# A change to a kernel

A Trainium2 kernel in raw Bass. Each change is traced through the code before it is run; then its result is given, and at the end why.

## The inputs

From the reference program:

~~~python
kernel_name = 'mk_xattn_seq_d4_seqx_r4_e2b37e'
~~~

The reference program's inputs, by name, type and shape:

~~~text
x: float32 [2, 1024, 256]
ctx_1024: float32 [2, 77, 256]
itok_BxS_0_255: int32 [2, 1024]
mask_Bx1x1xS2_if1: int32 [2, 1, 1, 77]
L0_xattn_w_qkv: float32 [256, 768]
L0_xattn_b_qkv: float32 [768]
L0_xattn_w_ckv: float32 [256, 512]
L0_xattn_b_ckv: float32 [512]
L0_xattn_g1: float32 [256]
L0_xattn_be1: float32 [256]
L0_xattn_g2: float32 [256]
L0_xattn_be2: float32 [256]
L0_xattn_gf: float32 [256]
L0_xattn_bf: float32 [256]
L0_xattn_w1: float32 [256, 1024]
L0_xattn_b1: float32 [1024]
L0_xattn_w2: float32 [1024, 256]
L0_xattn_b2: float32 [256]
L1_xattn_Wq: float32 [3, 256, 256]
L1_xattn_bq: float32 [3, 256]
L1_xattn_Wk: float32 [3, 256, 256]
L1_xattn_bk: float32 [3, 256]
L1_xattn_Wv: float32 [3, 256, 256]
L1_xattn_bv: float32 [3, 256]
L1_xattn_gamma: float32 [3, 256]
L1_xattn_beta: float32 [3, 256]
L1_xattn_Wff: float32 [3, 256, 256]
L1_xattn_bff: float32 [3, 256]
L2_xattn_gamma_q: float32 [256]
L2_xattn_gamma_kv: float32 [256]
L2_xattn_Wq: float32 [256, 256]
L2_xattn_Wk: float32 [256, 256]
L2_xattn_Wv: float32 [256, 256]
L2_xattn_Wo: float32 [256, 256]
L3_xattn_wv: float32 [16, 16]
L3_xattn_wk: float32 [16, 16]
L3_xattn_wq: float32 [16, 16]
L3_xattn_w_out: float32 [256, 256]
L3_xattn_b_out: float32 [256]
L3_xattn_g1: float32 [256]
L3_xattn_beta1: float32 [256]
L3_xattn_w_ff1: float32 [256, 1024]
L3_xattn_b_ff1: float32 [1024]
L3_xattn_w_ff2: float32 [1024, 256]
L3_xattn_b_ff2: float32 [256]
L3_xattn_g2: float32 [256]
L3_xattn_beta2: float32 [256]
~~~

## The kernel

This version passes the check below. Parts that the changes do not touch are left out, as marked.

~~~python
from contextlib import ExitStack
import concourse.bass as bass
from concourse import mybir
F32 = mybir.dt.float32
F32R = mybir.dt.float32r
BF16 = mybir.dt.bfloat16
I32 = mybir.dt.int32
ALU = mybir.AluOpType
ACT = mybir.ActivationFunctionType
AX = mybir.AxisListType
ds = bass.ds
B, T, D, F, SC = 2, 1024, 256, 1024, 77
P = 128
TOK = B * T
NT = TOK // P
TB = T // P
CH = 512
NC = TOK // CH
KT = D // P
# ... lines 20 to 22 left out
COLS = {"L0q": 0, "L0k": 2, "L0c": 4, "L0f": 6, "L1q": 14, "L1k": 20, "L3f": 26, "g1": 34, "be1": 36,
# ... lines 24 to 27 left out
NEG3_ROUND = -9.972771014849226e+19
# ... lines 29 to 34 left out
class LoadSems:
    def __init__(self, s):
        (self.x, self.w0, self.w1a, self.w1b, self.w1c, self.w2, self.w3, self.ctx, self.masks, self.cleared,
         self.out) = s[0:11]
        self.x_chunks = s[11:15]
class NormSems:
    def __init__(self, s):
        self.step, self.var_ready, self.std_ready, self.scale_ready, self.normed, self.weighted, self.finished = s
class TurnSems:
    def __init__(self, s):
        self.turned, self.taken = s
class SquareSems:
    def __init__(self, s):
        self.product2, self.taken2 = s
class FeedForwardSems:
    def __init__(self, s):
        self.hid_product, self.hid_ready, self.hid_high, self.hid_split, self.hid_used, self.added, \
            self.x_high, self.x_split = s
class SplitSems:
    def __init__(self, s):
        self.w_high, self.w_low = s
class ProjectSems:
    def __init__(self, s):
        self.product, self.evacuated, self.split, self.step, self.v_product, self.v_taken, self.v_ready = s[0:7]
        self.stored, self.v_stored, self.first_part = s[7:11], s[11:15], s[15]
class AttentionSems:
    def __init__(self, s):
        (self.s_ready, self.p_ready, self.gated, self.pv_tile, self.copied, self.chunk_ready, self.chunk_free,
         self.max_ready, self.max_split, self.cleared, self.summed, self.denominated, self.tile_summed,
         self.denominators_copied, self.first_rows) = s[0:15]
        self.loaded = s[15:22]
        self.rows_sent = s[22:25]
class WindowSems:
    def __init__(self, s):
        (self.ctx_moments, self.ctx_rooted, self.ctx_scaled, self.ctx_turned, self.ctx_taken, self.kv_product,
# ... lines 70 to 75 stand in the diff
class ContextSems:
    def __init__(self, s):
        self.key_product, self.keys_ready, self.value_product, self.values_ready, self.zeros_found = s
class LayerSems:
    def __init__(self, s):
        (self.turned, self.taken, self.f_product, self.f_taken, self.split, self.v_product, self.v_taken,
         self.v_ready, self.encoded, self.keyed, self.diagonal, self.scored, self.centred, self.raised, self.summed,
         self.weighed, self.p_turned, self.p_taken, self.valued, self.added) = s[0:20]
        self.stored, self.v_stored = s[20:24], s[24:28]
class FeatureItem:
    def __init__(self, mms, n, func, bias, reverse, dst):
        self.mms, self.n, self.func, self.bias, self.reverse, self.dst = mms, n, func, bias, reverse, dst
class ValueItem:
    def __init__(self, mms, p, row, g, dst):
        self.mms, self.p, self.row, self.g, self.dst = mms, p, row, g, dst
class KeyTile:
    def __init__(self, c, kind, j, diag, q0, first, last, index):
        self.c, self.kind, self.j, self.diag, self.q0 = c, kind, j, diag, q0
        self.first, self.last, self.index = first, last, index
class Attention:
    def __init__(self, dh, n, ctx, self_keys, causal, window, scale, masked, query_mask):
        self.dh, self.n, self.ctx, self.self, self.causal = dh, n, ctx, self_keys, causal
        self.window, self.scale, self.masked, self.query_mask = window, scale, masked, query_mask
class LayerItems:
    def __init__(self, features, values):
        self.features, self.values = features, values
class Weights:
    def __init__(self, qkv=None, ckv=None, w1=None, w2=None, out=None, bd=None):
        self.qkv, self.ckv, self.w1, self.w2, self.out, self.bd = qkv, ckv, w1, w2, out, bd
# ... lines 105 to 107 left out
def program(nc, ctx, a, out):
    def sb(name, shape, dt=F32):
        return ctx.enter_context(nc.sbuf_tensor(name, shape, dt))
    def lasting(prefix, n):
        return [ctx.enter_context(nc.semaphore(f"{prefix}_{i}")) for i in range(n)]
    sets = [[ctx.enter_context(nc.semaphore(f"set{r}_{i}")) for i in range(SEMAPHORES)] for r in range(3)]
    taken = {}
    def sems(stage, kind, count):
        n = taken.get(stage, 0)
        taken[stage] = n + count
        assert taken[stage] <= SEMAPHORES
        return kind(sets[stage % 3][n:n + count])
    def dram(name, shape, dt):
        return nc.dram_tensor(name, shape, dt, kind="Internal").ap()
    X = sb("x_res", [P, NT, D])
    Y = sb("y_tok", [P, NT * D])
    XT = sb("x_feat", [P, NT * D])
    WA = sb("w_even", [P, 6656])
    WB = sb("w_odd", [P, 4096])
    RA = sb("rows_even", [P, len(ROWS_L3) + 1, D])
    RB = sb("rows_odd", [P, len(ROWS_L1), D])
    STK = sb("stacks", [P, 2, 8192], F32R)
    VS = sb("v_group", [P, 2, 1152])
# ... lines 131 to 133 left out
    MB = sb("mask_rows", [P, TOK], BF16)
    COL = sb("cols", [P, NCOLS])
    CTXN = sb("ctx_tok", [P, B, D])
    CTXT = sb("ctx_feat", [P, KT, B * SC])
    ID = sb("ident", [P, P])
# ... lines 139 to 150 left out
    RS = sb("rstd", [P, NT])
# ... lines 152 to 155 left out
    MP = sb("neg_max_parts", [32, 3, 3, P], BF16)
# ... lines 157 to 160 left out
    KB = sb("key_bias", [P, NT])
    QM = sb("query_mask", [P, NT])
    KSUM = sb("key_sum", [P, NT])
    MI = sb("mask_int", [P, B * SC + B], I32)
# ... lines 165 to 167 left out
    PS = ctx.enter_context(nc.psum_tensor("banks", [P, 8, CH], F32))
    X2 = X[:, :, :].rearrange("p t d -> p (t d)")
    Y3 = Y[:, :].rearrange("p (t d) -> p t d", d=D)
    XTF = XT[:, :].rearrange("p (k n) -> p k n", k=KT)
# ... lines 172 to 178 left out
    V16 = dram("v16", (B, 4, P, 9, 128), F32)
# ... lines 180 to 182 left out
    def next_stage(e, who):
# ... lines 184 to 186 left out
        if who == "gpsimd":
            for sem in sets[(stages[who] - 1) % 3][0:taken.get(stages[who] - 1, 0)]:
                e.sem_clear(sem)
    def need(e, sem, value):
        if not (isinstance(value, int) and value <= 0):
            e.wait_ge(sem, value)
# ... lines 193 to 198 left out
    W3 = Weights(w1=wview(WA, 0, KT, F), w2=wview(WA, 2048, F // P, D), out=wview(WA, 4096, KT, D),
                         bd=[WA[:, 4608 + 128 * j:4608 + 128 * (j + 1)] for j in range(5)])
# ... lines 201 to 216 left out
    def load_more(e):
        for w, name in ((W0.w1, "w1"), (W0.w2, "w2")):
            e.dma_start(w, kp(a[name])).then_inc(ld.w1c, 16)
        e.dma_start(RB[:, :, :], a["rows1"].partition_broadcast(P)).then_inc(ld.w1a, 16)
# ... lines 221 to 227 left out
    def load_block3(e):
# ... lines 229 to 231 left out
        e.wait_ge(ld.cleared, 1)
        for j, n in enumerate("qkv"):
            for h in range(8):
                e.dma_start(W3.bd[j][16 * h:16 * h + 16, 16 * h:16 * h + 16], a["w3" + n]).then_inc(ld.w3, 16)
        e.dma_start(MI[:, 0:B * SC], a["mask"].rearrange("b s -> (b s)").partition_broadcast(P)).then_inc(ld.w3, 16)
        e.dma_start(MI[0:SC, B * SC:B * SC + B], a["mask"].rearrange("b s -> s b"), allow_slow_non_contiguous=True).then_inc(ld.w3, 16)
# ... lines 238 to 263 left out
    def ln(stage):
        return sems(stage, NormSems, 7)
# ... lines 266 to 269 left out
    def ln_steps(e, s, src, mode, eps, add=None, weighted=None, arrived=None):
        def statistics(c):
# ... lines 272 to 288 left out
            elif mode == "unbiased":
                e.tensor_scalar(VE[:, v], var, D / (D - 1.0), None, ALU.mult).then_inc(s.var_ready, 1)
            else:
                e.tensor_scalar(VE[:, v], var, eps, None, ALU.add).then_inc(s.var_ready, 1)
        def scales(c):
# ... lines 294 to 303 left out
            e.scalar_tensor_tensor(NB[:, v], MV[:, v, 0], -1.0, RS[:, v], ALU.mult, ALU.mult).then_inc(s.scale_ready, 1)
# ... lines 305 to 308 left out
    def ln_vector(e, s, src, mode, eps, add=None, weighted=None, arrived=None):
# ... lines 310 to 334 left out
    def ln_scalar(e, s, src, dst, mode, tn=None, cols=None):
# ... lines 336 to 342 left out
    def turn_chunk(e, s, c, src, ready=None):
# ... lines 344 to 351 left out
    def take_turned(e, s, c, cols=None):
        for k in range(KT):
            n = 2 * c + k
            scale, bias = cols or (None, None)
            e.wait_ge(s.turned, n + 1)
            e.activation(XTF[:, k, c * CH:(c + 1) * CH], PS[:, 4 + n % 4, :], ACT.Identity,
                         scale=1.0 if scale is None else COL[:, scale + k:scale + k + 1],
                         bias=0.0 if bias is None else COL[:, bias + k:bias + k + 1]).then_inc(s.taken, 1)
    def turn_tensor(e, s, src, ready=None):
        for c in range(NC):
            turn_chunk(e, s, c, src, ready)
    def turn_scalar(e, s, cols=None):
        for c in range(NC):
            take_turned(e, s, c, cols)
    def turn_square_tensor(e, tn, sq, w, src, ready=None):
# ... lines 367 to 372 left out
    def tokens(src3):
        return lambda t, k: src3[:, t, k * P:(k + 1) * P]
    def turn_ctx_tensor(e, s, src, ready=None, value=1):
# ... lines 376 to 403 left out
    def project_tensor(e, s, sections):
        for is_feature, it, i in in_order(sections):
            if is_feature:
                need(e, s.split, i - 3)
                for j, (l, r) in enumerate(it.mms):
                    m = e.matmul(PS[0:P, i % 4, 0:it.n], l, r, start=(j == 0), stop=(j == len(it.mms) - 1))
                m.then_inc(s.product, 1)
            else:
                need(e, s.v_taken, i - 3)
                for sl, mms in it.mms:
                    for j, (l, r) in enumerate(mms):
                        m = e.matmul(PS[0:it.p, 4 + i % 4, sl], l, r, start=(j == 0), stop=(j == len(mms) - 1))
                m.then_inc(s.v_product, 1)
    def project_scalar(e, s, sections, parts):
        for is_feature, it, i in in_order(sections):
            if not is_feature:
                continue
            e.wait_ge(s.product, i + 1)
            need(e, s.split, i - 1)
            e.activation(RBUF[:, i % 2, 0:it.n], PS[:, i % 4, 0:it.n], it.func, bias=it.bias).then_inc(s.evacuated, 1)
            if i >= 4:
                e.wait_ge(s.stored[i % 4], 16 * (i // 4))
            e.activation(part(parts, it, i, 0), PS[:, i % 4, 0:it.n], it.func, bias=it.bias).then_inc(s.first_part, 1)
    def project_vector(e, s, sections, parts, relu):
# ... lines 428 to 453 left out
        for is_feature, it, i in in_order(sections):
# ... lines 455 to 460 left out
            if parts == 3:
                p2, p3 = (part(parts, it, i, k) for k in (1, 2))
# ... lines 463 to 467 left out
    def project_sync(e, s, sections, parts, relu, A):
# ... lines 469 to 487 left out
        for number, (is_feature, it, i) in enumerate(in_order(sections)):
# ... lines 489 to 505 left out
    def project(stage):
        return sems(stage, ProjectSems, 16)
    def q_items(b, w, off, dst, bias, func, diag=False):
        its = []
        for half in range(T // CH):
            c = b * (T // CH) + half
            for m in range(KT):
                if diag:
                    mms = [(w, XTF[:, m, c * CH:(c + 1) * CH])]
                else:
                    mms = [(w[:, k, off + m * P:off + (m + 1) * P], XTF[:, k, c * CH:(c + 1) * CH]) for k in range(KT)]
                its.append(FeatureItem(
                    mms=mms, n=CH, func=func, bias=0.0 if bias is None else COL[:, bias + m:bias + m + 1],
                    reverse=dst is k3_dst, dst=dst(b, m)[:, :, half * CH:(half + 1) * CH]))
        return its
    def c_items(w, off, dst, bias, func, diag=False):
        its = []
        for m in range(KT):
            if diag:
                mms = [(w, CTXT[:, m, :])]
            else:
                mms = [(w[:, k, off + m * P:off + (m + 1) * P], CTXT[:, k, :]) for k in range(KT)]
            its.append(FeatureItem(
                mms=mms, n=B * SC, func=func, bias=0.0 if bias is None else COL[:, bias + m:bias + m + 1],
                reverse=dst is c3_dst, dst=dst(m)))
        return its
    q3_dst = lambda b, m: Q3[b * 2 + m].rearrange("k d h n -> (d h) k n")
    k3_dst = lambda b, m: K3[b * 2 + m].rearrange("k d h n -> (d h) k n")
    c3_dst = lambda m: C3[:, :, :, m].rearrange("k d h b n -> (d h) k (b n)")
# ... lines 535 to 537 left out
    def v_items(b, w, off, rowv, dst, ngroup, tile0):
        its = []
        for t in range(b * TB, (b + 1) * TB):
            mms = [(XTF[:, k, t * P:(t + 1) * P], w[:, k, off:off + D]) for k in range(KT)]
# ... lines 542 to 544 left out
    def vc_items(w, off, rowv, dst, ngroup, diag=False):
        its = []
        for b in range(B):
            lhs = [CTXT[:, k, b * SC:(b + 1) * SC] for k in range(KT)]
            if diag:
                mms = [(slice(k * P, (k + 1) * P), [(lhs[k], w)]) for k in range(KT)]
            else:
                mms = [(slice(0, D), [(lhs[k], w[:, k, off:off + D]) for k in range(KT)])]
            its.append(ValueItem(mms=mms, p=SC, row=rowv, g=ngroup,
                                       dst=dst[b, :, 0:SC, 0, :].rearrange("g p w -> p g w")))
        return its
    def attention(stage, dh, groups, ctx_keys=False, self_keys=False, causal=False, window=False, scale=1.0,
                  masked=False, query_mask=False, constants_kept=False, norm=None):
        A = Attention(dh=dh, n=groups, ctx=ctx_keys, self_keys=self_keys, causal=causal, window=window, scale=scale,
                            masked=masked, query_mask=query_mask)
        A.sums = dh == 64 and self_keys
        A.s = sems(stage, AttentionSems, 25)
        A.nh = 4 if dh == 16 else 2
        A.slots = (3 if self_keys else 7) if dh == 16 else (2 if self_keys else 3)
        A.turn = 3
        A.loop = False
        A.ahead = 1 if self_keys else 2
        A.pairs = A.nh // 2
        A.tiles = []
        for c in range(2):
# ... lines 570 to 572 left out
            for i, (kind, j) in enumerate(keys):
                diag = causal and kind == "self" and j >= 4 * c
                A.tiles.append(KeyTile(c=c, kind=kind, j=j, diag=diag, q0=P * (j - 4 * c) if diag else 0,
                                               first=i == 0, last=i == len(keys) - 1, index=len(A.tiles)))
        A.nt = len(A.tiles)
        A.nt0 = sum(t.c == 0 for t in A.tiles)
        A.steps = A.nt * A.pairs
        A.chunks = []
# ... lines 581 to 588 left out
        A.halved = self_keys and dh == 64
        A.norm = norm
        A.halves = [[i for i, (kind, h, of, _) in enumerate(A.chunks)
                     if (kind == "ctx" or of[0][0] < TB // 2) == (c == 0)] for c in range(2)]
        A.outs = ("E",) if dh == 16 else ("D", "E")
        A.parts = 3 if dh == 16 else 2
        A.work = [order(A, r) for r in range(-1, A.n + 1)]
        q_loads, kv_loads = (3, 4 * (ctx_keys + self_keys)) if dh == 16 else (3, 4)
        A.loads = q_loads + kv_loads * self_keys
        if dh == 64 and self_keys:
            A.loads = 4
        A.first_loads = (4 if dh == 16 else 7) * (not self_keys) + 4 * (dh == 64 and self_keys)
        A.constants_kept = constants_kept
        A.first_in_front = dh == 64
# ... lines 603 to 646 left out
        turn = sum(count(k + 1) for k in range(A.turn)) if A.loop else 0
# ... lines 648 to 672 left out
    STK1 = STK[:, :, :].rearrange("p u n -> p (u n)")
    VS1 = VS[:, :, :].rearrange("p u n -> p (u n)")
# ... lines 675 to 698 left out
    def load_group(e, A, g, u, pieces=(0, 1, 2, 3), cols=slice(0, T)):
# ... lines 700 to 733 left out
    def load_context(e, A, piece):
        sem = A.s.loaded[0]
        if piece == 3:
            V = V16 if A.dh == 16 else V64
            e.dma_start(VS1[0:SC, 0:A.n * P].rearrange("p (g w) -> p g w", g=A.n),
                        V.rearrange("b g p t w -> p (b g) t w")[0:SC, :, 0, :]).then_inc(sem, 16)
        elif A.dh == 16:
            k = slot16(A, 0)[1]
            row = sum(16 * (k1 - k0) for k0, k1 in K_RUNS[:piece])
            k0, k1 = K_RUNS[piece]
            e.dma_start(k[row:row + 16 * (k1 - k0), :, 0:SC],
                        C3[k0:k1].rearrange("k d h m b n -> (k d) (h m b) n")).then_inc(sem, 16)
        else:
            ka, kb = (x.bitcast(F32) for x in slot64(A, 0)[2:])
            dst, part = [(ka[0:64], 0), (ka[64:P], 0), (kb[0:64], 1)][piece]
            for b in range(B):
                e.dma_start(dst[:, 4 * b:4 * b + 4, 0:SC],
                            C2[part, :, b].rearrange("(h d) n -> d h n", d=64)).then_inc(sem, 16)
    LOAD_PIECES = 4
    def load_first(e, A, piece):
        load_group(e, A, 0, 0, (piece,))
# ... lines 755 to 809 left out
    def clear_slots(e, A):
        s = A.s
        if A.ctx:
            for u in range(A.slots if A.self else 1):
                fill(e, V_SLOTS[u][:, 0:P] if A.self else VS1[:, 0:A.n * P], 0.0)
        for u in range(0 if A.constants_kept else A.slots):
            if A.dh == 16:
                if A.self or u == 0:
                    k = slot16(A, u)[1]
                    fill(e, k[:, :, 0:P], 0.0)
                    fill(e, k[K16:K16 + M_ROWS, :, 0:SC], 1.0)
                if A.self:
                    fill(e, k[K16:K16 + M_ROWS, :, P:P + T], 1.0)
            else:
                qa, qb, ka, kb = (x.bitcast(F32) for x in slot64(A, u))
                fill(e, qb[64:96, :, :], 0.0)
                if A.self or u == 0:
                    if A.ctx:
                        fill(e, ka[:, :, :], 0.0)
                        fill(e, kb[0:64, :, :], 0.0)
                    fill(e, kb[64:96, :, :], 0.0)
                    fill(e, kb[64:66, :, 0:T if A.self else SC], 1.0)
        e.drain().then_inc(s.cleared, 1)
# ... lines 833 to 1234 left out
        scale, bias = cols or (None, None)
# ... lines 1236 to 1567 left out
    def context_tensor(e, s):
# ... lines 1569 to 1575 left out
        for b in range(B):
            for j in range(3):
                cols = slice(64 * j, 64 * j + P)
                o = PS[0:KROWS, 4 + b, j * P:(j + 1) * P]
                for k in range(KT):
                    e.matmul(o, REP[:, k, b, KROWS * j:KROWS * (j + 1)], W1[0]["v"][:, k, cols], start=k == 0, stop=False,
                             skip_group_check=True)
# ... lines 1583 to 1625 left out
        def add(table, key, use=True):
            if use:
                table[key] = len(table)
# ... lines 1629 to 1651 left out
    def layer_tensor(e, s, nm, l, front, items, A):
        turns, features, values = layer_numbers(front)
        depth = 1 if front else 2
        def turn(kind, c, src):
            for k in range(KT):
                n = turns[kind, c, k]
                need(e, s.taken, n - 1)
                for j in range(4):
                    m = e.transpose(PS[:, 2 + n % 2, j * P:(j + 1) * P], src[:, 4 * c + j, k * P:(k + 1) * P], ID[:, :])
                m.then_inc(s.turned, 1)
        def turn_mask(c):
# ... lines 1663 to 1665 left out
            for j in range(4):
                m = e.matmul(PS[:, 2 + n % 2, j * P:(j + 1) * P], ONEB[:, :], DK[:, j, :], start=True, stop=True,
                             skip_group_check=True)
# ... lines 1669 to 1765 left out
    def layer_scalar(e, s, nm, l, front):
        turns, features, values = layer_numbers(front)
        norm = -1 if front else 1
        def take(kind, c, cols=None):
            for k in range(KT):
                n = turns[kind, c, k]
                e.wait_ge(s.turned, n + 1)
                scale, bias = cols or (None, None)
                e.activation(XTF[:, k, c * CH:(c + 1) * CH], PS[:, 2 + n % 2, :], ACT.Identity,
                             scale=1.0 if scale is None else COL[:, scale + k:scale + k + 1],
                             bias=0.0 if bias is None else COL[:, bias + k:bias + k + 1]).then_inc(s.taken, 1)
        def take_mask(c):
            n = turns["mask", c, 0]
            e.wait_ge(s.turned, n + 1)
            e.activation(MB[:, c * CH:(c + 1) * CH], PS[:, 2 + n % 2, :], ACT.Copy).then_inc(s.taken, 1)
# ... lines 1781 to 1786 left out
        def take_projected(c, j):
# ... lines 1788 to 1793 left out
            if i >= 4:
                e.wait_ge(s.stored[i % 4], 16 * (i // 4))
            e.activation(LPART[i % 4][:, 0, :], PS[:, n % 2, :], ACT.Relu, bias=bias).then_inc(s.f_taken, 1)
        def raise_to(t):
            e.wait_ge(s.centred, t + 1)
            p = PROB[t % 2][:, 0:4 * SC]
            e.activation(p, p, ACT.Exp, scale=0.125).then_inc(s.raised, 1)
# ... lines 1801 to 1838 left out
    def layer_vector(e, s, nm, l, front, items, A):
# ... lines 1840 to 1849 left out
        def centre(t):
# ... lines 1851 to 1855 left out
            e.tensor_tensor(PROB[t % 2][:, 0:4 * SC].rearrange("p (h n) -> p h n", h=4), o,
                            MX[:, 0:4].unsqueeze(2).broadcast_to([P, 4, SC]), ALU.subtract).then_inc(s.centred, 1)
        def total(t):
# ... lines 1859 to 1864 left out
            e.tensor_scalar(weight(t), rec, QM[:, t:t + 1], None, ALU.mult).then_inc(s.summed, 1)
        def add(t):
            e.wait_ge(s.valued, t + 1)
            e.tensor_tensor(X[:, t, :], X[:, t, :], PS[:, 7, 0:D], ALU.add).then_inc(s.added, 1)
        def leaky(c, p):
# ... lines 1870 to 1872 left out
            e.wait_ge(s.v_product, n + 1)
            e.tensor_tensor(y, value_bank(front, n).rearrange("p (t d) -> p t d", t=2),
                            row(RB, ROWS_L1, f"bff{l}").unsqueeze(1).broadcast_to([P, 2, D]), ALU.add).then_inc(s.v_taken, 1)
# ... lines 1876 to 1888 left out
        def split(c, j):
            i = 4 * c + j
            e.wait_ge(s.f_taken, features["f", c, j] + 1)
            e.tensor_tensor(LPART[i % 4][:, 1, :], LBUF[:, i % 2, :], LPART[i % 4][:, 0, :].bitcast(F32), ALU.subtract)\
                .then_inc(s.split, 1)
        def value(c, j):
            n, i = values["v", c, j], 4 * c + j
            e.wait_ge(s.v_product, n + 1)
            if i >= 4:
                e.wait_ge(s.v_stored[i % 4], 16 * (i // 4))
            e.tensor_tensor(LVAL[i % 4], value_bank(front, n)[:, 0:D], items.values[c][j].row, ALU.add).then_inc(s.v_taken, 1)
# ... lines 1900 to 1912 left out
        for t in range(0 if front else 4, LSTEPS):
            c, i = divmod(t, 4)
            ok = lambda d: 0 <= c + d < NC
            if t == FIRST_PASS:
                e.memset(MXP[:, :], LOWEST)
                e.wait_ge(s.taken, turns["mask", 1, 0] + 1)
# ... lines 1919 to 1952 left out
    def layer_gpsimd(e, s, nm, l, front, A):
        turns, features, values = layer_numbers(front)
        norm = -1 if front else 1
        def weigh(t):
# ... lines 1957 to 1959 left out
            e.tensor_tensor(p, p, w, ALU.mult).then_inc(s.weighed, 1)
# ... lines 1961 to 1976 left out
        if not front:
            e.drain().then_inc(A.s.cleared, 1)
        for t in range(0 if front else 4, LSTEPS):
# ... lines 1980 to 1985 left out
            if front and t == 8:
                e.drain().then_inc(A.s.cleared, 1)
# ... lines 1988 to 1992 left out
            for n in weighed_now:
                e.wait_ge(nm.normed, n + 1)
                e.tensor_tensor(four(X, n), four(Y3, n), wide(row(RB, ROWS_L1, f"gamma{l}")), ALU.mult).then_inc(nm.weighted, 1)
    def layer_sync(e, s, items, A):
        for c in range(NC):
            for j in range(4):
                i = 4 * c + j
                if i == 8:
                    for u in range(4):
                        e.wait_ge(s.v_stored[u], 32)
                    e.wait_ge(A.s.cleared, 1)
                    load_group(e, A, 0, 0, (3,))
                e.wait_ge(s.split, i + 1)
                e.dma_start(items.features[c][j].dst, LPART[i % 4].bitcast(F32)).then_inc(s.stored[j], 16)
                e.wait_ge(s.v_ready, i + 1)
                e.dma_start(items.values[c][j].dst, LVAL[i % 4].rearrange("p (g w) -> p g w", g=2)).then_inc(s.v_stored[j], 16)
                if c in (1, 2) and j > 0:
                    if j == 1:
                        e.wait_ge(s.stored[0], 16 * c + 16)
                        e.wait_ge(s.stored[2], 16 * c)
                        e.wait_ge(A.s.cleared, 1)
                    load_group(e, A, 0, 0, (j - 1,), slice((c - 1) * CH, c * CH))
        send_first_rows(e, A, 0)
        for u in range(4):
            e.wait_ge(s.stored[u], 16 * NC)
            e.wait_ge(s.v_stored[u], 16 * NC)
    EPS_RMS, EPS_DEN = 1.1920929e-07, 1e-06
    UNITS = NT // 2
# ... lines 2021 to 2027 stand in the diff
    XU = XT[:, 0:1024].rearrange("p (s k n) -> p s k n", s=2, k=KT)
# ... lines 2029 to 2035 stand in the diff
    SW, WT = (OT[:, 2 * NH3 * i:2 * NH3 * (i + 1)] for i in range(2))
    WN = OT[:, 4 * NH3:8 * NH3].rearrange("p (s n) -> p s n", s=2)
    DEN = OT[:, 8 * NH3:8 * NH3 + 32].rearrange("p (t h) -> p t h", t=2)
# ... lines 2039 to 2042 left out
    def window_prepare_gpsimd(e):
        e.wait_ge(ld.w3, 16 * W3_LOADS)
        e.tensor_tensor(CTXG[0:SC], CTXN[0:SC, :, :], gkv[0:SC, :].unsqueeze(1).broadcast_to([SC, B, D]), ALU.mult)
        for j in range(2):
            e.tensor_copy(W3.bd[3 + j].rearrange("p (d h) -> p d h", h=8), W3.bd[j].rearrange("p (h d) -> p d h", h=8))
    def window_prepare_scalar(e, hot):
        e.wait_ge(ld.w2, 64)
        for k in range(KT):
            e.activation(WQ[:, k, :].rearrange("p (f h d) -> p f h d", f=KT, h=8), by_head(W2["q"][:, k, :]), ACT.Identity,
                         scale=COL[:, COLS["gq"] + k:COLS["gq"] + k + 1])
        e.wait_ge(ld.masks, 16)
        for j in range(NEAR):
            e.activation(HOT[0:SC, j, :], IDX[0:SC, :], ACT.Square, bias=SHIFT[0:SC, j:j + 1]).then_inc(hot.squared, 1)
# ... lines 2056 to 2062 stand in the diff
                for k in range(KT):
                    m = e.transpose(PS[:, 4, k * D + i * P:k * D + (i + 1) * P], X[:, 2 * u + i, k * P:(k + 1) * P], ID[:, :])
            m.then_inc(s.turned, 1)
        def queries(u):
            e.wait_ge(s.taken, u + 1)
            need(e, s.q_taken, u)
            for i in range(2):
                for k in range(KT):
                    m = e.matmul(PS[:, 5, i * D:(i + 1) * D], XU[:, u % 2, k, i * P:(i + 1) * P], WQ[:, k, :],
                                 start=k == 0, stop=k == KT - 1, skip_group_check=True)
            m.then_inc(s.q_product, 1)
        def gather(t, near, cols, done):
            for j in range(NEAR):
                for part in (KV_H, KV_L):
                    m = e.matmul(near[:, j, :], HOT[0:SC, j, t * P:(t + 1) * P], part[0:SC, t // TB, cols],
                                 start=part is KV_H, stop=part is KV_L, skip_group_check=True)
            m.then_inc(done, 1)
        def gather_keys(t):
            need(e, s.k_used, t)
            gather(t, K_NEAR, slice(0, D), s.k_gathered)
        def gather_values(t):
            need(e, s.v_taken, t)
            gather(t, V_NEAR, slice(D, 2 * D), s.v_gathered)
        def turn_back(u):
            e.wait_ge(s.summed, 2 * u + 2)
# ... lines 2088 to 2094 stand in the diff
            need(e, s.added, u)
            for i in range(2):
                for k in range(KT):
# ... lines 2098 to 2103 stand in the diff
        m.then_inc(s.ctx_turned, 1)
        turn(0)
        e.wait_ge(s.ctx_taken, 1)
        for b in range(B):
            for k in range(KT):
                e.matmul(PS[0:SC, b, 0:D], CTXGT[:, k, b * SC:(b + 1) * SC], by_head(W2["k"][:, k, :]),
                         start=k == 0, stop=k == KT - 1, skip_group_check=True)
            for k in range(KT):
                m = e.matmul(PS[0:SC, b, D:2 * D], CTXGT[:, k, b * SC:(b + 1) * SC], W2["v"][:, k, :],
                             start=k == 0, stop=k == KT - 1, skip_group_check=True)
# ... lines 2114 to 2139 stand in the diff
            e.activation(XU[:, u % 2], PS[:, 4, :].rearrange("p (k n) -> p k n", k=KT), ACT.Copy).then_inc(s.taken, 1)
        def root(c):
            e.wait_ge(s.moments, c + 1)
            e.activation(SD[:, 4 * c:4 * c + 4], VE[:, 4 * c:4 * c + 4], ACT.Sqrt, scale=16.0).then_inc(s.rooted, 1)
        def take_queries(u):
            e.wait_ge(s.q_product, u + 1)
            e.wait_ge(s.scaled, u // 2 + 1)
            need(e, s.k_used, 2 * u - 2)
            for i in range(2):
                m = e.activation(QU[:, u % 2, i, :], PS[:, 5, i * D:(i + 1) * D], ACT.Identity,
                                 scale=RS[:, 2 * u + i:2 * u + i + 1])
            m.then_inc(s.q_taken, 1)
        def take_values(t):
            e.wait_ge(s.v_gathered, t + 1)
            need(e, s.summed, t - 3)
            e.activation(VN[:, t // 2 % 2, t % 2], V_NEAR, ACT.Copy).then_inc(s.v_taken, 1)
        def take_back(u):
            e.wait_ge(s.o_turned, u + 1)
            need(e, s.o_product, u - 1)
            e.activation(OU[:, u % 2], PS[:, 6, :].rearrange("p (k n) -> p k n", k=KT), ACT.Copy).then_inc(s.o_taken, 1)
        e.wait_ge(s.ctx_turned, 1)
        e.activation(CTXGT.rearrange("p k (b n) -> p k b n", b=B),
                     PS[:, 6, :].rearrange("p (k b n) -> p k b n", k=KT, b=B)[:, :, :, 0:SC], ACT.Copy).then_inc(s.ctx_taken, 1)
# ... lines 2163 to 2167 left out
        e.wait_ge(s.ctx_scaled, 1)
        for b in range(B):
            e.activation(KV_H[0:SC, b, :], PS[0:SC, b, :], ACT.Identity, scale=RS[0:SC, 8 + b:9 + b])
            m = e.activation(KV_F[0:SC, b, :], PS[0:SC, b, :], ACT.Identity, scale=RS[0:SC, 8 + b:9 + b])
# ... lines 2172 to 2181 stand in the diff
            if u + 2 < UNITS:
# ... lines 2183 to 2191 stand in the diff
            e.drain()
            e.scalar_tensor_tensor(VE[0:p, v], VE[0:p, v], EPS_RMS, var, ALU.add, ALU.add).then_inc(done, 1)
        def moments(c):
            for t in range(4 * c, 4 * c + 4):
# ... lines 2196 to 2201 left out
        def scale(c):
            e.wait_ge(s.rooted, c + 1)
            e.reciprocal(RS[:, 4 * c:4 * c + 4], SD[:, 4 * c:4 * c + 4]).then_inc(s.scaled, 1)
        def score(t):
            u, i = divmod(t, 2)
            e.wait_ge(s.q_taken, u + 1)
            e.wait_ge(s.k_gathered, t + 1)
            e.tensor_tensor(QK[:, i], K_NEAR, QU[:, u % 2, i, :].unsqueeze(1).broadcast_to([P, NEAR, D]), ALU.mult)\
                .then_inc(s.k_used, 1)
            e.drain()
            e.tensor_reduce(SW[:, NH3 * i:NH3 * (i + 1)], QK[:, i].rearrange("p j (h d) -> p (j h) d", d=16), AX.X, ALU.add)
        def weigh(u):
# ... lines 2214 to 2224 left out
            e.tensor_tensor(WN[:, u % 2].rearrange("p (t j h) -> p t j h", t=2, j=NEAR), w,
                            DEN.unsqueeze(2).broadcast_to([P, 2, NEAR, 16]), ALU.mult).then_inc(s.weighed, 1)
        def add(u):
            e.wait_ge(s.o_product, u + 1)
            x = X[:, 2 * u:2 * u + 2, :]
            e.tensor_tensor(x, x, PS[:, 7, :].rearrange("p (t n) -> p t n", t=2), ALU.add).then_inc(s.added, 1)
# ... lines 2231 to 2236 left out
        mean_square(slice(8, 8 + B), SC, s.ctx_moments)
        moments(0)
        e.wait_ge(s.ctx_rooted, 1)
        e.reciprocal(RS[0:SC, 8:8 + B], SD[0:SC, 8:8 + B]).then_inc(s.ctx_scaled, 1)
# ... lines 2241 to 2271 stand in the diff
    ln1 = [ln(5), ln(7), ln(9)]
    at1 = [None] + [attention(4 + 2 * l, 64, 4, self_keys=True, scale=0.125, masked=True, query_mask=True,
# ... lines 2274 to 2291 stand in the diff
    sections0 = [(q_items(b, W0.qkv, 0, q3_dst, COLS["L0q"], ID_F) + q_items(b, W0.qkv, D, k3_dst, COLS["L0k"], ID_F),
                  v_items(b, W0.qkv, 2 * D, bv0, V16, 4, 1)) for b in range(B)]
    sections0[0] = (c_items(W0.ckv, 0, c3_dst, COLS["L0c"], ID_F) + sections0[0][0],
                    vc_items(W0.ckv, D, bcv0, V16, 4) + sections0[0][1])
    items1 = []
    for l in (1, 2):
        w, bv = W1[l], row(RB, ROWS_L1, f"bv{l}")
        q, k, v = [], [], []
        for b in range(B):
            q += q_items(b, w["q"], 0, q2_dst, COLS["L1q"] + 2 * l, RELU)
            k += q_items(b, w["k"], 0, k2_dst, COLS["L1k"] + 2 * l, RELU)
            v += v_items(b, w["v"], 0, bv, V64, 2, 0)
# ... lines 2304 to 2311 stand in the diff
    block = ctx.enter_context(nc.Block())
    @block.sync
    def _(e):
        nxt = lambda: next_stage(e, "sync")
# ... lines 2316 to 2337 left out
        attention_sync(e, at1[2])
        load_block2(e)
        nxt()
        e.dma_start(IDX, a["idx"].rearrange("b t -> (b t)").partition_broadcast(P)).then_inc(ld.masks, 16)
# ... lines 2342 to 2350 stand in the diff
        o = out.rearrange("b (t p) d -> p (b t) d", p=P)
        for c in range(NC):
            e.wait_ge(ln3o.finished, c + 1)
# ... lines 2354 to 2356 left out
    def _(e):
        nxt = lambda: next_stage(e, "gpsimd")
# ... lines 2359 to 2369 left out
        e.memset(WA[:, 4608:4992], 0.0).then_inc(ld.cleared, 1)
# ... lines 2371 to 2373 left out
        nxt()
        attention_gpsimd(e, at1[2])
        nxt()
# ... lines 2377 to 2386 stand in the diff
    @block.tensor
    def _(e):
        nxt = lambda: next_stage(e, "tensor")
        nxt()
        turn_ctx_tensor(e, tn0c, CTXN)
        turn_tensor(e, tn0, tokens(Y3), ln0.normed)
        nxt()
        project_tensor(e, p0, sections0)
# ... lines 2395 to 2397 left out
        first_ffn_tensor(e, ff0, sp0, cx, ln0f, tn0f)
# ... lines 2399 to 2403 left out
        layer_tensor(e, ly[1], ln1[1], 1, False, items1[1], at1[2])
        nxt()
        attention_tensor(e, at1[2])
# ... lines 2407 to 2417 stand in the diff
        last_ffn_tensor(e, ff3, sp3, tn3o, sq3, ln3, tn3f)
    @block.scalar
    def _(e):
        nxt = lambda: next_stage(e, "scalar")
# ... lines 2422 to 2425 left out
        project_scalar(e, p0, sections0, 3)
# ... lines 2427 to 2442 left out
            square_root(e, ln1[2], c)
            normalise(e, ln1[2], c, X, Y3, "unbiased")
        for c in range(2, NC):
# ... lines 2446 to 2456 stand in the diff
        last_ffn_scalar(e, ff3, sp3, tn3o, sq3, ln3, tn3f, ln3o)
    @block.vector
    def _(e):
        nxt = lambda: next_stage(e, "vector")
# ... lines 2461 to 2463 left out
        project_vector(e, p0, sections0, 3, False)
# ... lines 2465 to 2467 left out
        first_ffn_vector(e, ff0, cx, ln02, ln0f)
# ... lines 2469 to 2473 left out
        layer_vector(e, ly[1], ln1[1], 1, False, items1[1], at1[2])
        nxt()
        attention_vector(e, at1[2])
# ... lines 2477 to 2488 stand in the diff
        last_ffn_vector(e, ff3, sq3, ln3, ln3o)
def kernel(**inputs):
    import numpy as np
# ... lines 2492 to 2526 left out
~~~

## The check

Each version is built for the chip and then run in the instruction-level simulator with its race detector on. The run must end, and the outputs must be finite and agree with the reference within bounds. A version can fail by a data race, a semaphore race, a deadlock, NaN or inf, wrong values, a read of memory that it has not written, or a refusal by the build. The simulator fills memory that was never written with NaN and refuses most reads of bytes that still belong to an earlier tile.

## Change 1, to the kernel above

~~~diff
--- before.py
+++ after.py
@@ -70,6 +70,10 @@
          self.kv_copied, self.kv_split, self.moments, self.rooted, self.scaled, self.turned, self.taken, self.q_product,
          self.q_taken, self.k_gathered, self.k_used, self.v_gathered, self.v_taken, self.weighed, self.summed,
          self.o_turned, self.o_taken, self.o_product, self.added) = s
+class QuerySems:
+    def __init__(self, s):
+        self.x_turned, self.x_taken, self.product, self.taken, self.split, self.v_product, self.v_taken, self.v_stored = s[0:8]
+        self.stored = s[8:11]
 class HotSems:
     def __init__(self, s):
         self.squared, = s
@@ -2021,7 +2025,7 @@
     NEAR = 3
     HOT = STK[:, 1, 0:NEAR * TOK].rearrange("p (j n) -> p j n", j=NEAR)
     IDX = VS[:, :, :].rearrange("p u n -> p (u n)")[:, 0:TOK].bitcast(I32)
-    KV_H, KV_L = (STK[:, 0, 1024 * i:1024 * (i + 1)].rearrange("p (b n) -> p b n", b=B) for i in range(2))
+    KV_H, KV_L = (STK1[:, 14336 + 1024 * i:14336 + 1024 * (i + 1)].rearrange("p (b n) -> p b n", b=B) for i in range(2))
     CTXG = RB[:, 0:B, :]
     WQ = RB[:, 3:3 + KT, :]
     CTXGT = SCR[:, 0:KT * B * SC].rearrange("p (k n) -> p k n", k=KT)
@@ -2029,7 +2033,12 @@
     OU = XT[:, 1024:2048].rearrange("p (s k n) -> p s k n", s=2, k=KT)
     QU = XT[:, 2048:3072].rearrange("p (s t n) -> p s t n", s=2, t=2)
     KV_F = XT[:, 3072:4096].rearrange("p (b n) -> p b n", b=B)
-    SUM = VS[:, :, :].rearrange("p u n -> p (u n)")[:, 0:3 * 2 * D].rearrange("p (s t n) -> p s t n", s=3, t=2)
+    SUM = [x.rearrange("p (t n) -> p t n", t=2) for x in (VS1[:, 1024:1536], VS1[:, 1536:2048], WB[:, 1536:2048])]
+    XQ = WA[:, 5248:6272].rearrange("p (k n) -> p k n", k=KT)
+    QF = Y[:, 0:1024].rearrange("p (s n) -> p s n", s=2)
+    RBF = RB[:, :, :].rearrange("p r n -> p (r n)")
+    QP = [x.bitcast(BF16).rearrange("p (k n) -> p k n", k=3) for x in (RBF[:, 1280:2048], RBF[:, 2048:2816], XT[:, 3072:3840])]
+    VC = [WA[:, 5248 + CH * b:5248 + CH * (b + 1)] for b in range(B)]
     QK = WB[:, 0:2 * NEAR * D].rearrange("p (s j n) -> p s j n", s=2, j=NEAR)
     VN = Y[:, 1024:1024 + 4 * NEAR * D].rearrange("p (s t j n) -> p s t j n", s=2, t=2, j=NEAR)
     NH3 = NEAR * 16
@@ -2056,7 +2065,12 @@
         for j in range(NEAR):
             e.wait_ge(hot.squared, j + 1)
             e.activation(HOT[0:SC, j, :], HOT[0:SC, j, :].bitcast(F32), ACT.Relu, scale=-1.0, bias=1.0)
-    def window_tensor(e, s):
+    def query_banks(c):
+        return ((4, 4), (5, 5)) if c < 2 else ((0, 1), (2, 3))
+    def query_part(i, k):
+        it = query_items[i]
+        return QP[i % 3][:, 2 - k if it.reverse else k, 0:it.n]
+    def window_tensor(e, s, z):
         def turn(u):
             need(e, s.taken, u)
             for i in range(2):
@@ -2088,7 +2102,7 @@
             need(e, s.o_taken, u)
             for i in range(2):
                 for k in range(KT):
-                    m = e.transpose(PS[:, 6, k * D + i * P:k * D + (i + 1) * P], SUM[:, u % 3, i, k * P:(k + 1) * P], ID[:, :])
+                    m = e.transpose(PS[:, 6, k * D + i * P:k * D + (i + 1) * P], SUM[u % 3][:, i, k * P:(k + 1) * P], ID[:, :])
             m.then_inc(s.o_turned, 1)
         def project_out(u):
             e.wait_ge(s.o_taken, u + 1)
@@ -2098,6 +2112,38 @@
                     m = e.matmul(PS[:, 7, i * D:(i + 1) * D], OU[:, u % 2, k, i * P:(i + 1) * P], W2["o"][:, k, :],
                                  start=k == 0, stop=k == KT - 1, skip_group_check=True)
             m.then_inc(s.o_product, 1)
+        def contexts():
+            for i in range(KT):
+                (l, r), = query_items[i].mms
+                m = e.matmul(PS[:, 7, 256 * i:256 * i + B * SC], l, r, start=True, stop=True, skip_group_check=True)
+                m.then_inc(z.product, 1)
+            for b, it in enumerate(context_values):
+                for sl, mms in it.mms:
+                    (l, r), = mms
+                    m = e.matmul(PS[0:it.p, 2 + b, sl], l, r, start=True, stop=True, skip_group_check=True)
+                m.then_inc(z.v_product, 1)
+        def turn_queries(c, k):
+            n = 2 * c + k
+            bank = query_banks(c)[0][k]
+            e.wait_ge(s.added, 2 * c + 2)
+            if n == 0:
+                e.wait_ge(s.taken, UNITS)
+            if c == 2:
+                e.wait_ge(s.k_used, NT)
+            need(e, z.x_taken, n if c < 2 else n - 1 if c == 3 else 0)
+            for j in range(4):
+                m = e.transpose(PS[:, bank, j * P:(j + 1) * P], X[:, 4 * c + j, k * P:(k + 1) * P], ID[:, :])
+            m.then_inc(z.x_turned, 1)
+        def new_queries(c, m):
+            n = 2 * c + m
+            bank = query_banks(c)[1][m]
+            if n == 0:
+                e.wait_ge(s.q_taken, UNITS)
+            if c == 2:
+                e.wait_ge(s.v_taken, NT)
+            e.wait_ge(z.x_taken, n + 1)
+            need(e, z.taken, KT + n if c < 2 else KT + n - 1 if c == 3 else 0)
+            e.matmul(PS[:, bank, :], W3.bd[3], XQ[:, m, :], start=True, stop=True).then_inc(z.product, 1)
         for b in range(B):
             for k in range(KT):
                 m = e.transpose(PS[:, 6, (k * B + b) * P:(k * B + b) * P + SC], CTXG[0:SC, b, k * P:(k + 1) * P], ID[0:SC, 0:SC])
@@ -2114,26 +2160,68 @@
         m.then_inc(s.kv_product, 1)
         queries(0)
         turn(1)
+        contexts()
         e.wait_ge(s.kv_split, 1)
+        e.wait_ge(z.v_taken, B)
         for u in range(UNITS):
             gather_keys(2 * u)
             gather_values(2 * u)
             if u + 1 < UNITS:
                 queries(u + 1)
+            else:
+                new_queries(0, 0)
             gather_keys(2 * u + 1)
             gather_values(2 * u + 1)
             if u + 2 < UNITS:
                 turn(u + 2)
+            elif u == UNITS - 2:
+                turn_queries(0, 0)
+            else:
+                turn_queries(1, 0)
             if u > 2:
                 project_out(u - 3)
             if u > 1:
                 turn_back(u - 2)
+            if u == UNITS - 2:
+                turn_queries(0, 1)
+        new_queries(0, 1)
+        turn_queries(1, 1)
         project_out(UNITS - 3)
         turn_back(UNITS - 2)
+        new_queries(1, 0)
         project_out(UNITS - 2)
         turn_back(UNITS - 1)
+        new_queries(1, 1)
+        for k in range(KT):
+            turn_queries(2, k)
         project_out(UNITS - 1)
-    def window_scalar(e, s):
+        for m in range(KT):
+            new_queries(2, m)
+        for k in range(KT):
+            turn_queries(3, k)
+        for m in range(KT):
+            new_queries(3, m)
+    def window_scalar(e, s, z):
+        def evaluate(i):
+            it = query_items[i]
+            e.wait_ge(z.product, i + 1)
+            need(e, z.split, i - 1)
+            if i < KT:
+                o = PS[:, 7, 256 * i:256 * i + it.n]
+            else:
+                c, m = divmod(i - KT, 2)
+                o = PS[:, query_banks(c)[1][m], :]
+            e.activation(QF[:, i % 2, 0:it.n], o, ACT.Copy)
+            if i >= 3:
+                e.wait_ge(z.stored[i % 3], 16 * (i // 3))
+            e.activation(query_part(i, 0), o, ACT.Copy).then_inc(z.taken, 1)
+        def take_turned_queries(c, k):
+            n = 2 * c + k
+            e.wait_ge(z.x_turned, n + 1)
+            need(e, z.product, KT + n - 1 if c > 0 else 0)
+            if n == 0:
+                e.wait_ge(z.v_stored, 16 * B)
+            e.activation(XQ[:, k, :], PS[:, query_banks(c)[0][k], :], ACT.Copy).then_inc(z.x_taken, 1)
         def take(u):
             e.wait_ge(s.turned, u + 1)
             need(e, s.q_product, u - 1)
@@ -2172,10 +2260,16 @@
         m.then_inc(s.kv_copied, 1)
         take_queries(0)
         take(1)
+        for i in range(KT):
+            evaluate(i)
         for u in range(UNITS):
             take_values(2 * u)
+            if u == UNITS - 1:
+                take_turned_queries(0, 1)
             if u + 1 < UNITS:
                 take_queries(u + 1)
+            else:
+                evaluate(KT)
             take_values(2 * u + 1)
             if u % 2 == 0 and u // 2 + 1 < NC:
                 root(u // 2 + 1)
@@ -2183,9 +2277,34 @@
                 take(u + 2)
             if u > 1:
                 take_back(u - 2)
+            if u >= UNITS - 2:
+                take_turned_queries(u - UNITS + 2, 0)
+        evaluate(KT + 1)
+        take_turned_queries(1, 1)
         take_back(UNITS - 2)
+        evaluate(KT + 2)
         take_back(UNITS - 1)
-    def window_vector(e, s):
+        evaluate(KT + 3)
+        for c in (2, 3):
+            for k in range(KT):
+                take_turned_queries(c, k)
+            for m in range(KT):
+                evaluate(KT + 2 * c + m)
+    def window_vector(e, s, z):
+        def split(i):
+            r = QF[:, i % 2, 0:query_items[i].n]
+            e.wait_ge(z.taken, i + 1)
+            e.tensor_tensor(r, r, query_part(i, 0), ALU.subtract)
+            e.drain()
+            e.tensor_copy(query_part(i, 1), r)
+            e.drain()
+            e.tensor_tensor(query_part(i, 2), r, query_part(i, 1), ALU.subtract).then_inc(z.split, 1)
+        def context_value(b):
+            it = context_values[b]
+            e.wait_ge(z.v_product, b + 1)
+            dst = VC[b][0:it.p, :].rearrange("p (h w) -> p h w", w=32)[:, :, 0:16]
+            src = PS[0:it.p, 2 + b, 0:D].rearrange("p (h w) -> p h w", h=16)
+            e.tensor_copy(dst, src).then_inc(z.v_taken, 1)
         def mean_square(v, p, done):
             mean, var = MV[0:p, v, 0], MV[0:p, v, 1]
             e.tensor_tensor(VE[0:p, v], mean, mean, ALU.mult)
@@ -2241,31 +2360,74 @@
         scale(0)
         e.wait_ge(s.kv_copied, 1)
         e.tensor_tensor(KV_L[0:SC], KV_F[0:SC], KV_H[0:SC].bitcast(F32), ALU.subtract).then_inc(s.kv_split, 1)
+        for v in VC:
+            e.memset(v, 1.0)
+        e.drain()
+        for b in range(B):
+            context_value(b)
         for u in range(UNITS):
             score(2 * u)
             score(2 * u + 1)
             weigh(u)
+            if u < KT:
+                split(u)
+            if u == KT:
+                e.tensor_scalar(MB[:, 0:B * SC], MI[:, 0:B * SC], 0.0, NEG3_ROUND, ALU.is_equal, ALU.mult)
+                e.tensor_scalar(KB[0:SC, 0:B], MI[0:SC, B * SC:B * SC + B], 0.0, NEG3_ROUND / 16, ALU.is_equal, ALU.mult)
             if u % 2 == 0 and u // 2 + 1 < NC:
                 moments(u // 2 + 1)
             if u > 2:
                 add(u - 3)
             if u % 2 == 0 and u // 2 + 1 < NC:
                 scale(u // 2 + 1)
-        for u in range(UNITS - 3, UNITS):
-            add(u)
+        split(KT)
+        add(UNITS - 3)
+        split(KT + 1)
+        add(UNITS - 2)
+        split(KT + 2)
+        split(KT + 3)
+        add(UNITS - 1)
+        for i in range(KT + 4, KT + 2 * NC):
+            split(i)
     def window_gpsimd(e, s):
         for t in range(NT):
             u, i = divmod(t, 2)
             e.wait_ge(s.weighed, u + 1)
             e.wait_ge(s.v_taken, t + 1)
             need(e, s.o_turned, u - 2)
-            v, o = VN[:, u % 2, i], SUM[:, u % 3, i, :]
+            v, o = VN[:, u % 2, i], SUM[u % 3][:, i, :]
             vh = v.rearrange("p j (h d) -> p (j h) d", d=16)
             e.tensor_tensor(vh, vh, WN[:, u % 2, NH3 * i:NH3 * (i + 1)].unsqueeze(2).broadcast_to([P, NH3, 16]), ALU.mult)
             e.drain()
             e.tensor_tensor(o, v[:, 0, :], v[:, 1, :], ALU.add)
             e.drain()
             e.tensor_tensor(o, o, v[:, 2, :], ALU.add).then_inc(s.summed, 1)
+    def window_sync(e, z, A):
+        def store(i):
+            it = query_items[i]
+            e.wait_ge(z.split, i + 1)
+            e.dma_start(it.dst, QP[i % 3][:, :, 0:it.n]).then_inc(z.stored[i % 3], 16)
+        for b, it in enumerate(context_values):
+            e.wait_ge(z.v_taken, b + 1)
+            e.dma_start(it.dst, VC[b][0:it.p, :].rearrange("p (g w) -> p g w", g=it.g)).then_inc(z.v_stored, 16)
+        for i in range(KT):
+            store(i)
+        e.wait_ge(A.s.cleared, 1)
+        e.wait_ge(z.v_stored, 16 * B)
+        load_context(e, A, 3)
+        for i in range(KT):
+            e.wait_ge(z.stored[i], 16)
+        for piece in range(3):
+            load_context(e, A, piece)
+        for i in range(KT, KT + 2 * NC):
+            if i == KT + 4:
+                for u in range(3):
+                    e.wait_ge(z.stored[u], 32)
+                for piece in range(3):
+                    load_first(e, A, piece)
+            store(i)
+        for u in range(3):
+            e.wait_ge(z.stored[u], 64 if u == 0 else 48)
     turn = lambda n: sems(n, TurnSems, 2)
     sq = lambda n: sems(n, SquareSems, 2)
     ff = lambda n: sems(n, FeedForwardSems, 8)
@@ -2274,18 +2436,18 @@
                               constants_kept=l == 2, norm=ln1[l]) for l in (1, 2)]
     ly = [sems(5 + 2 * l, LayerSems, 28) for l in (0, 1)]
     at0 = attention(3, 16, 8, ctx_keys=True, self_keys=True, causal=True, scale=0.25)
-    at3 = attention(13, 16, 8, ctx_keys=True, scale=0.0625, masked=True)
-    p0, p3 = project(2), project(12)
-    wd, hot = sems(10, WindowSems, 25), sems(9, HotSems, 1)
+    at3 = attention(11, 16, 8, ctx_keys=True, scale=0.0625, masked=True)
+    p0 = project(2)
+    wd, hot, wq = sems(10, WindowSems, 25), sems(9, HotSems, 1), sems(10, QuerySems, 11)
     cx = sems(4, ContextSems, 5)
     ln0, ln02, ln0f = ln(1), ln(4), ln(4)
-    ln3, ln3o = ln(14), ln(14)
+    ln3, ln3o = ln(12), ln(12)
     tn0, tn0c, tn0f = turn(1), turn(1), turn(4)
     tn1f, sq1 = turn(9), sq(9)
-    tn3, tn3o, tn3f = turn(11), turn(14), turn(14)
-    sq3 = sq(14)
-    ff0, ff3 = ff(4), ff(14)
-    sp0, sp3 = sems(4, SplitSems, 2), sems(14, SplitSems, 2)
+    tn3o, tn3f = turn(12), turn(12)
+    sq3 = sq(12)
+    ff0, ff3 = ff(4), ff(12)
+    sp0, sp3 = sems(4, SplitSems, 2), sems(12, SplitSems, 2)
     W0_FF, W3_FF = WA[:, 2560:6656], WA[:, 0:4096]
     ID_F, RELU = ACT.Identity, ACT.Relu
     bv0, bcv0 = row(RA, ROWS_L0, "bv"), row(RA, ROWS_L0, "bcv")
@@ -2304,8 +2466,8 @@
         items1.append(LayerItems(features=[q[2 * c:2 * c + 2] + k[2 * c:2 * c + 2] for c in range(NC)],
                                  values=[v[4 * c:4 * c + 4] for c in range(NC)]))
     q = [q_items(b, W3.bd[3], 0, q3_dst, None, ID_F, diag=True) for b in range(B)]
-    sections3 = [(c_items(W3.bd[4], 0, c3_dst, None, ID_F, diag=True), vc_items(W3.bd[2], 0, None, V16, 4, diag=True)),
-                 (q[0], []), (q[1], [])]
+    query_items = c_items(W3.bd[4], 0, c3_dst, None, ID_F, diag=True) + q[0] + q[1]
+    context_values = vc_items(W3.bd[2], 0, None, V16, 4, diag=True)
     r3 = lambda n: RA[:, ROWS_L3.index(n), :]
     gkv = RA[:, len(ROWS_L3), :]
     col = lambda scale, bias, l=0: (COLS[scale] + 2 * l, None if bias is None else COLS[bias] + 2 * l)
@@ -2342,9 +2504,7 @@
         nxt()
         e.wait_ge(ld.w2, 64)
         e.wait_ge(ld.w3, 16 * W3_LOADS)
-        nxt()
-        nxt()
-        project_sync(e, p3, sections3, 3, False, at3)
+        window_sync(e, wq, at3)
         nxt()
         attention_sync(e, at3)
         nxt()
@@ -2377,10 +2537,8 @@
         ln_gpsimd(e, ln1[2], Y3, row(RB, ROWS_L1, "gamma2"), X)
         window_prepare_gpsimd(e)
         nxt()
+        clear_slots(e, at3)
         window_gpsimd(e, wd)
-        nxt()
-        nxt()
-        clear_slots(e, at3)
         nxt()
         nxt()
         last_ffn_gpsimd(e, sp3, ln3, ln3o)
@@ -2407,11 +2565,7 @@
         nxt()
         turn_square_tensor(e, tn1f, sq1, W1[2]["f"], tokens(Y3), ln1[2].normed)
         nxt()
-        window_tensor(e, wd)
-        nxt()
-        turn_tensor(e, tn3, tokens(X))
-        nxt()
-        project_tensor(e, p3, sections3)
+        window_tensor(e, wd, wq)
         nxt()
         attention_tensor(e, at3)
         nxt()
@@ -2446,11 +2600,7 @@
             take_turned(e, tn1f, c, col("gamma", "beta", 2))
         window_prepare_scalar(e, hot)
         nxt()
-        window_scalar(e, wd)
-        nxt()
-        turn_scalar(e, tn3)
-        nxt()
-        project_scalar(e, p3, sections3, 3)
+        window_scalar(e, wd, wq)
         nxt()
         attention_scalar(e, at3)
         nxt()
@@ -2477,12 +2627,7 @@
         nxt()
         last_norm_vector(e, ln1[2], sq1)
         nxt()
-        window_vector(e, wd)
-        nxt()
-        e.tensor_scalar(MB[:, 0:B * SC], MI[:, 0:B * SC], 0.0, NEG3_ROUND, ALU.is_equal, ALU.mult)
-        e.tensor_scalar(KB[0:SC, 0:B], MI[0:SC, B * SC:B * SC + B], 0.0, NEG3_ROUND / 16, ALU.is_equal, ALU.mult)
-        nxt()
-        project_vector(e, p3, sections3, 3, False)
+        window_vector(e, wd, wq)
         nxt()
         attention_vector(e, at3)
         nxt()
~~~

### Trace

1. Hunks in order.
   - `QuerySems`: 11 semaphores.
   - KV_H and KV_L move to STK1[14336:16384].
   - `SUM` becomes three separate views. `XQ`, `QF`, `QP` and `VC` are new views of WA, Y, RB and XT.
   - `window_tensor` gains `contexts`, `turn_queries` and `new_queries` on banks 0–5 and 7.
   - `window_scalar` gains `evaluate` and `take_turned_queries`. `window_vector` gains `split`, `context_value` and the MB/KB masks.
   - `window_gpsimd` indexes the new SUM, and `window_sync` is new.
   - Stages shrink from 14 to 12, with p3 and tn3 gone. `clear_slots(e, at3)` moves ahead of the window.

2. Semaphore room: stage 10 takes 25 + 11 = 36. Stages 5 and 7 take 7 + 28 = 35. The value of `SEMAPHORES` is left out, so the assert cannot be decided here.

3. Views. HOT is STK1 8192..14336 and KV starts at 14336, so they are disjoint. QK is WB 0..1536 and SUM[2] is 1536..2048. bd ends at 4608 + 640 = 5248, where XQ starts. VN begins at Y 1024 and QF ends there. WQ ends at RB row 5 = 1280, where QP[0] starts. A QP slot is 768 words = 1536 bf16 = 3×512. The row count of ROWS_L1 is left out; 2816 needs 11 rows.

4. Two shared views need order. QP[2] lies on KV_F. Its first writer is `evaluate(2)`, which needs `z.product` 3; that product follows the tensor queue's `e.wait_ge(s.kv_split, 1)`, so the KV_F read is over. XQ lies on VC. `take_turned_queries(0,0)` waits `z.v_stored` 32, which means both context stores have landed. Both close.

5. Early clearing: `fill(e, VS1[:, 0:A.n * P], 0.0)` covers VS1 0..1024, which was IDX. IDX is read by scalar in stage 9. gpsimd clears a stage's set on entering the next, which requires every engine to have left it; the ordering lines inside `next_stage` are left out. SUM now begins at 1024, so it is clear of the V tile. at3 uses set 11 % 3 = 2, whose last user was stage 8. MI was covered by gpsimd's `ld.w3` wait in stage 9.

6. Can the tail deadlock? UNITS = 8.
   - At u = 6 tensor issues `turn_queries(0,0)` on bank 4 (`s.taken` 8, `added` 2), then project_out(3), turn_back(4), and `turn_queries(0,1)` needing x_taken 1. Scalar gives that after take_back(4), whose turn_back(4) is already issued.
   - At u = 7 `new_queries(0,0)` needs q_taken 8, x_taken 1 and taken 2. `turn_queries(1,0)` needs x_taken 2, given by scalar right after take_values(14).
   - `new_queries(0,1)` needs taken 3, from evaluate(2).
   - `turn_queries(1,1)` needs x_taken 3, after take_back(5).
   - `new_queries(1,0)` needs taken 4, from evaluate(3), which needs split 2. Vector gave that at u = 1.
   - evaluate(4) needs split 3, and vector's split(2) comes first after its loop. add(7) waits for project_out(7), issued after the turns for c = 2, which need only added 6.
   - `turn_queries(3,0)` needs added 8 and x_taken 5. The last, `new_queries(3,1)`, needs taken 2 + 7 − 1 = 8.
   No cycle appears.

7. Store counts: items 0..9 give stored[0] four stores (64) and the others three (48), as the final waits say. At i = 6, all three at 32 means items 0..5 have landed, which are the context keys and batch 0. `evaluate(6)` waits stored[0] ≥ 32, matching items 0 and 3. These agree.

8. Late banks: the turns for c = 2 write banks 0 and 1 after k_used 16, and new_queries(2) writes 2 and 3 after v_taken 16. For c < 2, banks 4 and 5 each hold one result, and the next write waits for its take. Every increment there follows the last write of its result to its bank.

9. Early banks, in `contexts()`. The values use bank 2 + b, with the increment after both slices of that bank; tensor waits `z.v_taken` 2 before the gathers. The keys do otherwise: `PS[:, 7, 256 * i:256 * i + B * SC]` with `m.then_inc(z.product, 1)` inside the loop. Item 0 is bank 7 columns 0..154 and item 1 is bank 7 columns 256..410, on all 128 partitions.

10. What orders scalar's read of item 0 against the matmul of item 1? `evaluate(0)` has `e.wait_ge(z.product, i + 1)`, so 1 suffices, and `need(e, z.split, -1)` emits nothing. Two activations then read bank 7. Tensor has no wait between the two matmuls. Scalar is already past `take(1)`, which follows turn(1), so it may stand at that wait when product becomes 1. Nothing orders the second matmul's write against scalar's two reads.

11. Do disjoint columns excuse it? The Trainium skill's PSUM page says that any two engines on one bank and 32-partition quadrant at once collide even at disjoint columns, with no arbitration, and that the guard must be by bank and quadrant, not by address. Both accesses span all four quadrants. `start=True` clears only the written bits, not item 0's data, so values alone would stand.

12. Could later users of bank 7 also meet these reads? `project_out(0)` waits o_taken 1. take_back(0) follows evaluate(1) on scalar, and the skill calls that queue strict FIFO. That closes.

13. Operands: `context_value` and `split` have at most one PSUM input, gpsimd touches only SBUF, and QP stores are bf16 to bf16. VC is memset to 1.0 and drained before the copies. The padding in V16 thus gets ones.

14. Ranking: the fault met first is the unordered pair on bank 7 at the start of the window, scalar reading item 0 while TensorE writes item 1. It depends on the detector judging PSUM by bank. No cycle and no value fault was found on the printed lines. The forecast is a data race through a bank conflict, with some room for a pass if disjoint columns are let through.

Verdict before the run: it fails with a data race (chance of passing: 36 in 100).

### Result

The version failed with a data race.

~~~text
PsumBankConflict: PSUM bank conflict (core 0): Activation READ(banks) and the earlier PE WRITE(banks) both use PSUM bank 7, partitions 0-31, and nothing orders them: the earlier instruction is PE instruction #4430 and engine Activation is only synchronized with PE instructions through #4429.
Prior Instruction I-8224 :  PE Matmult out=[dt.float32@banks_set+3840:[[4096, 128], [1, 154]]] in=[dt.float32@ctx_feat_set+154:[[308, 128], [1, 154]], dt.float32@w_even_set+5120:[[6656, 128], [1, 128]]] start_tensor_calc=True stop_tensor_calc=True tile_size=(128, 128) tile_position=(0, 0)  update:S[set1_27]++1
Current Instruction I-12431 : ACT Activation wait:S[set1_27]>=1 out=[dt.float32@y_tok_set:[[4096, 128], [1, 154]]] in=[dt.float32@banks_set+3584:[[4096, 128], [1, 154]], 0, 1, 0] func=ActivationFunctionType.Copy 
~~~

## Trying a fix

Step 10 found this: PE #4430 is item 1's matmul at banks+3840, and the Activation at banks+3584 waits only for `set1_27` at 1, covering #4429. The first two evaluations must wait for both products; delaying the reads leaves the increments and later counts unchanged.

~~~diff
--- before.py
+++ after.py
@@ -2205,5 +2205,5 @@
         def evaluate(i):
             it = query_items[i]
-            e.wait_ge(z.product, i + 1)
+            e.wait_ge(z.product, max(i + 1, KT))
             need(e, z.split, i - 1)
             if i < KT:
~~~

Count 2 is reached only after both key matmuls, so neither read of item 0 can meet a write to bank 7. Tensor issues the two with no wait between them, so no cycle is added, and items from 2 on keep their counts. The other new banks are guarded on the printed lines. What remains is a hidden fault in left-out parts, such as the slot layout that the early `clear_slots` writes. A pass is likelier than not. Chance of passing: 77 in 100.

The patched version passed the check.

The run confirms the added order in the simulator; the patched version was not run on a chip. It cures the fault: both reads of item 0 now follow both key matmuls. The try's "The other new banks are guarded on the printed lines" claims too much: for banks 0 to 3 it needs the banks of `K_NEAR` and `V_NEAR`, whose definitions are left out. It gives up the overlap of item 0's evaluation with item 1's product. Another place to mend is `contexts()`, where tensor could wait for `z.taken` at 1 before the second matmul, at the cost of the same overlap.

## Why change 1 failed

The deciding rule comes from the PSUM page of the Trainium skill: TensorE and ScalarE must not use one bank and 32-partition quadrant at once, even at disjoint columns. Before the change, `project_tensor` put consecutive feature items in different banks, `i % 4`.

The same page measured TensorE-write against ScalarE-read as an error, and reports that colliding readers mostly get wrong data. A chip would be harmed whenever the two overlap; how often they would here was not measured.

The trace in hindsight. The forecast was right. Step 10 decided it, with step 11 supplying the bank rule. The result settles step 14's doubt about whether the detector judges by bank: it does, at disjoint columns. The patched version keeps everything else and passed, so the semaphore room left open in step 2, the row count in step 3 and the tail traced in step 6 all held in the check. Step 5 rested on the left-out lines of `next_stage`, step 8 on the left-out definitions of `K_NEAR` and `V_NEAR`, and step 13's "QP stores are bf16 to bf16" on the left-out dtype of `Q3` and `C3`. Step 14 named no second fault, and the run of the patched version showed none.

To carry over. When a change packs two results into one PSUM bank with an increment after each matmul, check that each read by another engine is ordered against every write to that bank and quadrant, either after the write or before it, even where the columns are disjoint.
